# A change to a kernel

A Trainium2 kernel in raw Bass. Each change is traced through the code before it is run; then its result is given, and at the end why.

## The inputs

From the reference program:

~~~python
kernel_name = 'mk_xattn_ffn_d4_seqx_r8_612d60'
~~~

The reference program's inputs, by name, type and shape:

~~~text
x: float32 [8, 128, 128]
ctx_1024: float32 [8, 128, 128]
L0_xattn_wq_w: float32 [128, 128]
L0_xattn_wq_b: float32 [128]
L0_xattn_wk_w: float32 [128, 128]
L0_xattn_wk_b: float32 [128]
L0_xattn_wv_w: float32 [128, 128]
L0_xattn_wv_b: float32 [128]
L0_xattn_wo_w: float32 [128, 128]
L0_xattn_wo_b: float32 [128]
L0_ffn_Wg: float32 [128, 8]
L0_ffn_gamma: float32 [8, 128]
L0_ffn_beta: float32 [8, 128]
L0_ffn_W1: float32 [8, 128, 512]
L0_ffn_b1: float32 [8, 512]
L0_ffn_W2: float32 [8, 512, 128]
L0_ffn_b2: float32 [8, 128]
L1_xattn_Wk: float32 [128, 128]
L1_xattn_bk: float32 [128]
L1_xattn_Wv: float32 [128, 128]
L1_xattn_bv: float32 [128]
L1_xattn_Wq: float32 [16, 128, 128]
L1_xattn_bq: float32 [16, 128]
L1_xattn_Wo: float32 [2048, 128]
L1_xattn_bo: float32 [128]
L1_xattn_Wg: float32 [128, 512]
L1_xattn_bg: float32 [512]
L1_xattn_Wl: float32 [128, 512]
L1_xattn_bl: float32 [512]
L1_xattn_Wm: float32 [512, 128]
L1_xattn_bm: float32 [128]
L1_xattn_g1: float32 [128]
L1_xattn_b1: float32 [128]
L1_xattn_g2: float32 [128]
L1_xattn_b2: float32 [128]
L1_ffn_Wg: float32 [128, 16]
L1_ffn_bg: float32 [16]
L1_ffn_bias: float32 [16]
L1_ffn_W1: float32 [16, 128, 256]
L1_ffn_b1: float32 [16, 256]
L1_ffn_W2: float32 [16, 256, 128]
L1_ffn_b2: float32 [16, 128]
L2_xattn_Wq: float32 [128, 128]
L2_xattn_bq: float32 [128]
L2_xattn_Wk: float32 [128, 128]
L2_xattn_bk: float32 [128]
L2_xattn_Wv: float32 [128, 128]
L2_xattn_bv: float32 [128]
L2_xattn_Wo: float32 [128, 128]
L2_xattn_bo: float32 [128]
L2_ffn_router_w: float32 [8, 128]
L2_ffn_w_gate: float32 [8, 128, 512]
L2_ffn_w_up: float32 [8, 128, 512]
L2_ffn_w_down: float32 [8, 512, 128]
L3_xattn_w_sim: float32 [384]
L3_xattn_b_sim: float32 [1]
L3_xattn_W_qv: float32 [512, 128]
L3_xattn_b_qv: float32 [128]
L3_ffn_router_w: float32 [8, 128]
L3_ffn_router_b: float32 [8]
L3_ffn_w1: float32 [8, 128, 512]
L3_ffn_b1: float32 [8, 512]
L3_ffn_w2: float32 [8, 512, 128]
L3_ffn_b2: float32 [8, 128]
L3_ffn_gamma: float32 [128]
L3_ffn_beta: float32 [128]
~~~

## The kernel

This version passes the check below. Parts that the changes do not touch are left out, as marked.

~~~python
import concourse.bass as bass
from concourse import mybir
from contextlib import ExitStack
NB, P, D = 8, 128, 128
T = NB * P
H = 16
DH = D // H
E0, F0 = 8, 512
E1, F1 = 16, 256
E2, F2 = 8, 512
F3 = 512
FM = 512
# ... lines 13 to 31 left out
    for step in range(groups):
        for stage, positions, lag in order:
# ... lines 34 to 37 left out
def pipelined(eng, order, groups, iterations, close):
    for stage, n, back in stages(order, groups, True, False):
        stage(0, n)
    close()
    if iterations > 1:
        with eng.Fori(1, iterations) as it:
            for stage, n, back in stages(order, groups, True, True):
                stage(it - back, n)
            close()
    for stage, n, back in stages(order, groups, False, True):
        stage(iterations - 1, n)
    close()
class Steps:
    def __init__(self, eng, sem):
        self.eng, self.sem, self.n = eng, sem, 0
    def one(self):
        self.n += 1
        return 1
# ... lines 56 to 60 left out
def build(nc, x_in, ctx_in, ctxT_in, cols_in, rows_in, sq_in, w0_in, w1q_in, w1o_in, w1m_in, w1_in,
# ... lines 62 to 69 left out
    with ctx:
# ... lines 71 to 76 left out
        xnT = sb("xn_feat", [D, T])
        ctxT = sb("ctx_feat", [D, T])
        kT = sb("keys_feat", [D, T])
        qT = sb("queries_feat", [D, T])
        iv = sb("values_ctx", [P, NB, D])
        mv = sb("values_state", [P, NB, D])
        xm = iv
        ctx_tok = mv
        att = sb("att_tok", [P, NB, D])
# ... lines 86 to 109 left out
        hT = hT_all
        normed = scratch[:, 4:8, :].rearrange("p (s a) t -> p s (a t)", s=2)
        w_in = sb("weights_in", [P, 1024])
        w_hi = sb("weights_in_hi", [P, 2, 1024], F32R)
        w_lo = sb("weights_in_lo", [P, 2, 1024], F32R)
# ... lines 115 to 121 left out
        in_hi = sb("input_hi", [D, 2, T], F32R)
        in_lo = sb("input_lo", [D, 2, T], F32R)
# ... lines 124 to 198 left out
        def row(name):
            at, n = ROWS[name]
            return rows[:, at:at + n]
        def row_b(name):
            return row(name)[:, None, :].broadcast_to([P, NB, D])
        def w(name, i=0, n=None):
            at, size = SQS[name]
            return sq[:, at + i:at + i + (n or size)]
        banks = [ctx.enter_context(nc.psum_tensor(f"banks{i}", [P, 2, 512], F32)) for i in range(4)]
        bank = [banks[i // 2][:, i % 2, :] for i in range(8)]
# ... lines 209 to 231 left out
        norm_tok_ready = sem("norm_tok_ready")
        transposed = sem("transposed")
        feat_ready = sem("feat_ready")
# ... lines 235 to 283 left out
        input_ready = sem("input_ready")
# ... lines 285 to 288 left out
        w_in_ready = [sem("w_in_ready0"), sem("w_in_ready1")]
# ... lines 290 to 293 left out
        projected_act = sem("projected_act")
# ... lines 295 to 326 left out
        rows_wanted = sem("rows_wanted")
# ... lines 328 to 355 left out
        class FFN:
# ... lines 357 to 359 left out
            def w1(self, part, sub, fc):
                return part[:, sub, fc * P:(fc + 1) * P]
            def up(self, part, sub, fc):
# ... lines 363 to 370 left out
            def hidden_bank(self, n, k):
                return k % 3 if self.gated else (self.FC * n + k) % 4
# ... lines 373 to 379 stand in the diff
        class Experts(FFN):
# ... lines 381 to 387 stand in the diff
                self.sums_turned_at = (7, 1) if gated else (5, 1)
                self.cw_rows, self.turn_at, self.gamma = cw_rows, turn_at, gamma
                self.steps, self.plain = 2 * experts, plain
                self.new_from = self.plain // 2
                self.ring = 8 // self.FC
                self.lag = self.ring // 2
# ... lines 394 to 411 left out
            def hidden_bank(self, step, fc):
                k = step * self.FC + fc
                return k % 2 if self.gated else k % 4
# ... lines 415 to 421 stand in the diff
                k = step * self.FC + fc
                return self.at["hidden"] + (2 * k + (2 if up else 1) if self.gated else k + 1)
            def first_count(self, step, fc):
                return self.at["first"] + step * self.FC + fc + 1
            def gated_count(self, step, fc):
                return self.at["gated"] + step * self.FC + fc + 1
            def scaled_count(self, step, fc):
                return self.at["scaled"] + (step - self.plain) * self.FC + fc + 1
# ... lines 430 to 450 left out
        cw_rows1 = nc.dram_tensor("cw_rows1", [E1, T], F32).ap()
        cw_rows2 = nc.dram_tensor("cw_rows2", [E2, T], F32).ap()
        ffn0 = Experts(E0, F0, False, ACT.Relu, "b1_0", None, cw_rows0, 4, 2, "gamma0")
        ffn1 = Experts(E1, F1, False, ACT.Relu, "b1_1", ffn0, cw_rows1, 6, 3)
# ... lines 455 to 469 left out
        def _(sp):
# ... lines 471 to 482 left out
            def load_weights(source, f, sub):
# ... lines 484 to 486 left out
                sp.dma_start(w_in[:, 0:cut], source[:, 0:cut]).then_inc(w_in_loaded, 16)
                sp.wait_ge(w_out_free[sub], 1)
                sp.sem_inc(w_out_free[sub], -1)
                sp.dma_start(w_out[:, sub, 0:end - cut], source[:, cut:end]).then_inc(w_out_loaded[sub], 16)
            def load_mixed(source, f, meanwhile=None):
                cut, end = f.in_columns(), f.columns()
                def load_first(e):
                    sp.wait_ge(w_loaded_free, 1)
                    sp.sem_inc(w_loaded_free, -1)
                    sp.dma_start(w_in[:, 0:cut], source[e, :, 0:cut]).then_inc(w_in_loaded, 16)
                def load_second(e):
                    if e < 2:
                        sp.wait_ge(w_out_free[e], 1)
                        sp.sem_inc(w_out_free[e], -1)
                    elif e < f.new_from + 2:
                        sp.wait_ge(outputs_done, f.outputs_count(f.last_step(e - 2)))
                    else:
                        sp.wait_ge(w2_split, f.split_count(e - 2))
                    sp.dma_start(w_out[:, e % 2, 0:end - cut], source[e, :, cut:end])\
                        .then_inc(w_out_loaded[e % 2], 16)
# ... lines 507 to 514 left out
                for e in range(2):
                    load_first(e)
                    load_second(e)
                if meanwhile:
                    meanwhile()
# ... lines 520 to 527 stand in the diff
                sp.sem_inc(cw_stored, -16)
                load_wide(f.new_from)
# ... lines 530 to 537 stand in the diff
                    load_second(e)
                    if e >= f.new_from + 2:
# ... lines 540 to 561 left out
        def _(pool):
# ... lines 563 to 593 left out
            def inverse_roots(halves=(0, 1)):
                for half in halves:
                    four = slice(4 * half, 4 * half + 4)
                    pool.wait_ge(var_ready, 1)
                    pool.sem_inc(var_ready, -1)
                    pool.tensor_tensor(rstd[:, four], var_eps[:, four], neg_half[:, four], ALU.pow)\
                        .then_inc(rstd_ready, 1)
# ... lines 601 to 612 left out
            def low_first(e):
# ... lines 614 to 617 left out
                pool.sem_inc(w_in_ready[e], 1)
                pool.sem_inc(w_loaded_free, 1)
            def narrow_attention(prune):
                def spread_queries_keys(it, n):
# ... lines 622 to 634 left out
                    pool.tensor_copy(q_b_hi[:, at, :], qT[:, tok]).then_inc(st.sem, st.one())
# ... lines 636 to 678 left out
                def low_gates(it, n):
# ... lines 680 to 683 left out
                    pool.sem_inc(w_in_ready[0], 1)
# ... lines 685 to 706 left out
            def low_weights(lo, raw, hi, gamma):
                if gamma is not None:
                    pool.tensor_scalar(raw, raw, gamma, None, ALU.mult).then_inc(st.sem, st.one())
                    pool.wait_ge(st.sem, st.n)
                return pool.tensor_tensor(lo, raw, hi, ALU.subtract)
            def split_weights(f, sub, gamma=None):
                n = slice(0, f.in_columns())
                pool.wait_ge(w_in_loaded, 16)
                pool.sem_inc(w_in_loaded, -16)
                pool.wait_ge(w_in_free[sub], 1)
                pool.sem_inc(w_in_free[sub], -1)
                pool.tensor_scalar(w_hi[:, sub, n], w_in[:, n], 1.0 if gamma is None else gamma, None, ALU.mult)\
                    .then_inc(st.sem, st.one())
                pool.wait_ge(st.sem, st.n)
                low_weights(w_lo[:, sub, n], w_in[:, n], w_hi[:, sub, n], gamma).then_inc(st.sem, st.one())
                pool.wait_ge(st.sem, st.n)
                pool.sem_inc(w_in_ready[sub], 1)
                pool.sem_inc(w_loaded_free, 1)
                st.close()
            def mixed(f):
                def split_first(e):
                    n = slice(0, f.in_columns())
                    pool.wait_ge(w1_rounded, f.round_count(e))
                    low_weights(w_lo[:, e % 2, n], w_in[:, n], w_hi[:, e % 2, n],
                                col(f.gamma, e) if f.gamma else None).then_inc(st.sem, st.one())
                    pool.wait_ge(st.sem, st.n)
                    pool.sem_inc(w_in_ready[e % 2], 1)
# ... lines 734 to 748 left out
                def scale(s, fc):
                    (e, half), h = f.order[s], h_full[:, f.slot(s, fc), :]
                    pool.wait_ge(cw_wide_loaded[e % 2], f.wide_count(e))
# ... lines 752 to 759 stand in the diff
                    split_first(4)
                split_second(f.new_from)
                for s in range(f.plain, f.steps):
# ... lines 763 to 775 left out
            def mlp_rows():
                pool.wait_ge(rows_wanted, 1)
                pool.sem_inc(rows_wanted, -1)
                pool.tensor_tensor(mv[:, :, :], xm[:, :, :], row_b("bm1"), ALU.add).then_inc(rows_added, 1)
# ... lines 780 to 784 left out
            def wide_attention():
# ... lines 786 to 805 left out
                def mlp_weights(it, n):
# ... lines 807 to 819 left out
                    if n == 18:
                        pool.wait_ge(st.sem, st.n)
                        pool.sem_inc(w_in_ready[0], 1)
# ... lines 823 to 835 left out
            inverse_roots((0, 1, 1))
            mixed(ffn0)
            low_heads(wq1, wq_hi, wq_lo, 0, 1)
            inverse_roots((1,))
            wide_attention()
            inverse_roots((1,))
# ... lines 842 to 850 stand in the diff
            inverse_roots((1,))
            mixed(ffn2)
# ... lines 853 to 861 left out
            pool.wait_ge(rows_wanted, 1)
            pool.sem_inc(rows_wanted, -1)
# ... lines 864 to 872 left out
        def _(act):
            st = Steps(act, act_steps)
            def enter_halves(f, begun=False):
                def take(half):
                    act.wait_ge(transposed, 1)
# ... lines 878 to 888 stand in the diff
            def enter_narrow(prune):
                for half in range(2):
                    tokens = slice(half * 512, (half + 1) * 512)
                    act.wait_ge(keys_projected, 2 * prune + half + 1)
                    act.activation(in_hi[:, 0, tokens], bank[2 + half][:, :], ACT.Identity,
# ... lines 894 to 897 left out
            def take_state(half, at):
                act.wait_ge(transposed, 1)
                act.sem_inc(transposed, -1)
                act.activation(xnT[:, half * 512:(half + 1) * 512], bank[at][:, :], ACT.Copy).then_inc(feat_ready, 1)
# ... lines 902 to 919 left out
            def round_heads(raw, hi, k):
                act.activation(hi[k], head_group(raw, k), ACT.Copy).then_inc(attn_rounded, 1)
# ... lines 922 to 924 left out
            def enter_experts(half):
                act.wait_ge(transposed, 1)
                act.sem_inc(transposed, -1)
                tokens = slice(half * 512, (half + 1) * 512)
                act.activation(in_hi[:, 0, tokens], bank[6 + half][:, :], ACT.Copy).then_inc(input_hi_ready, 1)
            def take_router_tokens(half):
                act.wait_ge(transposed, 1)
                act.sem_inc(transposed, -1)
                act.activation(xnT[:, half * 512:(half + 1) * 512], bank[4 + 3 * half][:, :], ACT.Copy)\
                    .then_inc(feat_ready, 1)
            def evacuate_context_keys():
                for half in range(2):
                    act.wait_ge(projected_act, half + 1)
                    act.activation(kT[:, half * 512:(half + 1) * 512], bank[2 + half][:, :], ACT.Identity,
# ... lines 939 to 945 stand in the diff
                act.sem_inc(transposed, -1)
                tokens = slice(half * 512, (half + 1) * 512)
                act.activation(xnT[:, tokens], bank[4 + half][:, :], ACT.Copy).then_inc(feat_ready, 1)
                act.activation(in_hi[:, 0, tokens], bank[4 + half][:, :], ACT.Copy)\
                    .then_inc(input_hi_ready, 1)
            def wide_attention():
# ... lines 952 to 955 left out
                def round_headsT(it, n):
                    act.wait_ge(headsT_done, n + 1)
                    act.activation(headsT_hi[:, n % 2, :], bank[5][:, :], ACT.Copy).then_inc(headsT_hi_ready, 1)
                def queries(it, n):
# ... lines 960 to 969 left out
                def copy_sums(it, n):
                    act.wait_ge(wo_done, 1 + n // 16)
                    act.activation(y_wide, bank[6][:, :], ACT.Copy).then_inc(y_copied, 1)
                def exps(it, n):
# ... lines 974 to 978 left out
                            .then_inc(wide_probs_ready, 1)
                    act.activation(self_exp[:, n % 2, :], self_arg[:, n % 2, :], ACT.Exp)\
# ... lines 981 to 989 stand in the diff
                                (copy_sums, (15, 31), 6)], 32, 1, st.close)
            def router_exp():
# ... lines 992 to 1015 left out
            def mixed(f, before_sums=None):
# ... lines 1017 to 1025 left out
                def high_part(s, fc):
                    j = f.slot(s, fc)
                    act.wait_ge(weighted_ready, f.weighted_count(s, fc))
                    if f.gated:
                        act.activation(h_hi[:, j, :], bank[f.up_bank(s, fc)][:, :], ACT.Copy).then_inc(hi_ready, 1)
# ... lines 1031 to 1037 left out
                def round_first(e):
# ... lines 1039 to 1045 left out
                    else:
                        act.activation(w_hi[:, e % 2, n], w_in[:, n], ACT.Copy).then_inc(w1_rounded, 1)
                def round_second(e):
# ... lines 1049 to 1053 left out
                    act.activation(w2_hi[:, e % 2, n], w_out[:, e % 2, n], ACT.Copy).then_inc(w2_rounded, 1)
                def copy_weights():
                    for half in range(2):
                        act.wait_ge(cw_turned, f.at["turned"] + half + 1)
                        act.activation(cwT[0:f.E, half * 512:(half + 1) * 512],
                                       bank[f.turned[half]][0:f.E, :], ACT.Copy).then_inc(cw_rows_ready, 1)
                def copy_sums(half):
                    act.wait_ge(outputs_done, f.outputs_count(f.steps - 3 + 2 * half))
                    act.activation(y_feat[:, 4 * half:4 * half + 4, :], b4(f.sums[half]), ACT.Copy)\
                        .then_inc(sums_ready, 1)
                if f.gamma:
                    act.wait_ge(shift_ready, 2)
                for s in range(f.plain):
# ... lines 1067 to 1073 stand in the diff
                            tokens_in(1)
                        first_layer(s, fc)
                    if s in (2, 3):
# ... lines 1077 to 1083 stand in the diff
                    if f.gated:
                        for fc in range(4):
                            first_layer(s, fc)
                    elif f.FC == 2:
                        if s > f.plain:
# ... lines 1089 to 1115 left out
            act.activation(shift_copy, bank[3][:, :], ACT.Copy).then_inc(shift_copied, 1)
# ... lines 1117 to 1145 left out
            for g in range(2):
                act.wait_ge(x3_t, g + 1)
                act.activation(probT[:, 0, 4 * g:4 * g + 4, :], b4(g), ACT.Copy).then_inc(x3_te, 1)
            for g in range(2):
                act.wait_ge(x3_pv, g + 1)
                act.activation(kT[:, g * 512:(g + 1) * 512], bank[6 + g][:, :], ACT.Copy).then_inc(x3_pv_copied, 1)
# ... lines 1152 to 1154 left out
        def _(pe):
            def mm(o, l, rh, start=True, stop=True, **kw):
                return pe.matmul(o, l, rh, start=start, stop=stop, **kw)
            def keep_busy(at, products):
                for _ in range(products):
                    mm(bank[at][:, 0:P], ident[:, :], ident[:, :])
            def transpose_half(half, src, at):
                pe.wait_ge(norm_tok_ready, 1)
                pe.sem_inc(norm_tok_ready, -1)
# ... lines 1164 to 1169 left out
            def project(weight, src, at, halves=(0, 1), done=projected):
                for half in halves:
                    mm(bank[at + half][:, :], weight, src[:, half * 512:(half + 1) * 512])\
                        .then_inc(done, 1)
# ... lines 1174 to 1178 left out
            def split_products(o, left, right, start, stop):
                mm(o, left(LOW), right(HIGH), start=start, stop=False)
                mm(o, left(HIGH), right(LOW), start=False, stop=False)
                return mm(o, left(HIGH), right(HIGH), start=False, stop=stop)
# ... lines 1183 to 1188 left out
            def narrow_attention(prune):
# ... lines 1190 to 1198 left out
                def scores(it, n):
# ... lines 1200 to 1330 left out
            def wide_attention():
                def queries(it, n):
                    h, tokens = n % 16, slice(n // 16 * 512, n // 16 * 512 + 512)
                    if n % 16 == 0:
                        pe.wait_ge(input_ready, 1)
                        pe.sem_inc(input_ready, -1)
                    if n == 0:
                        pe.wait_ge(attn_split, 1)
                    elif n == 8:
                        pe.wait_ge(attn_split, 3)
                    split_products(bank[0][:, :], lambda part: head_part((wq_lo, wq_hi)[part], h),
                                   lambda part: (in_lo, in_hi)[part][:, 0, tokens], True, True)\
                        .then_inc(heads_q_done, 1)
                def turn_state(it, n):
                    transpose_half(1, xn, 5)
# ... lines 1346 to 1352 stand in the diff
                def own_sums(it, n):
                    if n == 0:
# ... lines 1355 to 1365 left out
                def scores(it, n):
# ... lines 1367 to 1408 left out
                        t = pe.transpose(b4(3)[:, i, :], y_wide[:, i * P:(i + 1) * P], ident[:, :])
                    t.then_inc(y_turned, 1)
# ... lines 1411 to 1446 stand in the diff
                        m.then_inc(h_done, 1)
                def output(half):
# ... lines 1449 to 1451 left out
                    keep_busy(6 + half if f.gated else 7, 4 + 5 * (half and f.gated))
# ... lines 1453 to 1456 left out
                    for t in range(4):
                        tokens = slice(t * P, (t + 1) * P)
# ... lines 1459 to 1474 left out
                if f.gated:
                    pe.wait_ge(feat_ready, 2)
                    pe.sem_inc(feat_ready, -2)
# ... lines 1478 to 1482 left out
                t.then_inc(sums_turned, 1)
            def mixed(f, b2, source, router):
# ... lines 1485 to 1497 stand in the diff
                    if e == 0:
                        pe.wait_ge(input_ready, 1)
                        pe.sem_inc(input_ready, -1)
                    tokens = slice(half * 512, (half + 1) * 512)
# ... lines 1502 to 1532 left out
                def routing():
                    pe.wait_ge(feat_ready, 2)
                    pe.sem_inc(feat_ready, -2)
                    route(router, f.E, xnT, f.logits)
                def turn_weights():
                    pe.wait_ge(cw_ready, 1)
                    pe.sem_inc(cw_ready, -1)
                    pe.wait_ge(logits_read, 1)
                    pe.sem_inc(logits_read, -1)
                    for half in range(2):
                        if f.gated and half == 1:
                            pe.wait_ge(outputs_read, f.read_count(0))
                        for i in range(4):
                            t = pe.transpose(b4(f.turned[half])[0:f.E, i, :], cw[:, 4 * half + i, 0:f.E],
                                             ident[:, :])
                        t.then_inc(cw_turned, 1)
                def plain_output(s):
                    e, half = f.order[s]
                    sub = e % 2
                    if half == 0:
                        pe.wait_ge(w_out_loaded[sub], 16)
                        pe.sem_inc(w_out_loaded[sub], -16)
                    if f.gated:
                        pe.wait_ge(gated_ready, f.gated_count(s, f.FC - 1))
                        if s in (1, 2):
                            pe.wait_ge(cw_rows_ready, f.at["turned"] + s)
                        if s == 3:
                            pe.wait_ge(outputs_read, f.read_count(1))
                    else:
                        pe.wait_ge(first_ready, f.first_count(s, f.FC - 1))
                        if s >= 2:
                            pe.wait_ge(outputs_read, f.read_count(s - 2))
                    for t in range(4):
                        for fc in range(f.FC):
                            m = mm(b4(f.plain_banks[s])[:, t, :], h_full[:, f.slot(s, fc), t * P:(t + 1) * P],
                                   f.w2(sub, fc), start=(fc == 0), stop=(fc == f.FC - 1))
                    m.then_inc(outputs_done, 1)
# ... lines 1570 to 1598 left out
                for s in range(f.steps + f.lag):
                    if s < f.steps:
                        hidden(s)
                    if s == 1 and f.gamma:
                        transpose_half(1, xn, 7)
                        plain_output(0)
                        pe.wait_ge(feat_ready, 2)
# ... lines 1606 to 1612 stand in the diff
                    if f.gamma and s == 2:
                        turn_weights()
# ... lines 1615 to 1628 stand in the diff
            pe.wait_ge(ctx_loaded, 16)
            project(w("wk0"), ctxT, 2, (0, 1), keys_projected)
            transpose_tiles(xn)
            pe.wait_ge(feat_ready, 1)
            pe.sem_inc(feat_ready, -1)
            project(w("wq0"), xnT, 6, (0,))
# ... lines 1635 to 1649 left out
            pe.wait_ge(feat_ready, 1)
            pe.sem_inc(feat_ready, -1)
# ... lines 1652 to 1660 left out
            pe.wait_ge(feat_ready, 1)
            pe.sem_inc(feat_ready, -1)
# ... lines 1663 to 1732 left out
        def _(dve):
            st = Steps(dve, dve_steps)
            def norm_stats(half, src, eps):
                batches = range(4 * half, 4 * half + 4)
                four = slice(4 * half, 4 * half + 4)
                dve.wait_ge(st.sem, st.n)
                for b in batches:
                    dve.bn_stats(stats[:, b, :], src[:, b, :]).then_inc(st.sem, st.one())
                dve.wait_ge(st.sem, st.n)
                for b in batches:
                    dve.bn_aggr(mean_var[:, b, :], stats[:, b, :]).then_inc(st.sem, st.one())
                dve.wait_ge(st.sem, st.n)
                dve.tensor_scalar(var_eps[:, four], mean_var[:, four, 1], eps, None, ALU.add)\
                    .then_inc(st.sem, st.one())
                dve.wait_ge(st.sem, st.n)
                dve.sem_inc(var_ready, 1)
            def norm_apply(half, src, dst, give=None, gamma=None, shift=None, meanwhile=None):
                batches = range(4 * half, 4 * half + 4)
                if gamma:
                    for b in batches:
                        dve.scalar_tensor_tensor(src[:, b, :], src[:, b, :], mean_var[:, b, 0:1],
                                                 row(gamma), ALU.subtract, ALU.mult)\
                            .then_inc(st.sem, st.one())
                    dve.wait_ge(st.sem, st.n)
                if meanwhile:
                    meanwhile()
                dve.wait_ge(rstd_ready, 1)
                dve.sem_inc(rstd_ready, -1)
                for b in batches:
                    if gamma:
                        dve.scalar_tensor_tensor(dst[:, b, :], src[:, b, :], rstd[:, b:b + 1], shift(b),
                                                 ALU.mult, ALU.add).then_inc(st.sem, st.one())
                    else:
                        dve.tensor_scalar(dst[:, b, :], src[:, b, :], mean_var[:, b, 0:1], rstd[:, b:b + 1],
                                          ALU.subtract, ALU.mult).then_inc(st.sem, st.one())
                dve.wait_ge(st.sem, st.n)
                if give:
                    dve.sem_inc(give, 1)
            def norm_half(half, src, dst, eps, *args):
                norm_stats(half, src, eps)
                norm_apply(half, src, dst, *args)
# ... lines 1774 to 1789 left out
            def split_keys(prune):
                for half in range(2):
                    tokens = slice(half * 512, (half + 1) * 512)
# ... lines 1793 to 1820 left out
            def narrow_attention(prune):
# ... lines 1822 to 1916 left out
                else:
                    pipelined(dve, [(inverse_sums, range(UNITS), 2), (maxima, range(UNITS), 0),
# ... lines 1919 to 1926 stand in the diff
                        dve.wait_ge(projected, 1)
                        dve.sem_inc(projected, -1)
                        dve.tensor_tensor(mv[:, 4 * half:4 * half + 4, :], b4(4 + half),
                                          row("bv1")[:, None, :].broadcast_to([P, 4, D]), ALU.add)\
                            .then_inc(state_values_ready, 1)
                def second_tokens(it, n):
                    split_input(1)
# ... lines 1934 to 1948 left out
                def weights(it, n):
# ... lines 1950 to 1959 left out
                def heads_out(it, n):
# ... lines 1961 to 1967 left out
                def residual(it, n):
# ... lines 1969 to 1973 left out
                    dve.tensor_tensor(att[:, four, :], xn[:, four, :], b4(3), ALU.add).then_inc(y_read, 1)
                    if n == 31:
                        dve.wait_ge(y_read, 2)
                def statistics(it, b):
                    dve.wait_ge(y_read, 1)
                    for i in (b, b + 1):
                        dve.bn_stats(stats[:, i, :], att[:, i, :]).then_inc(st.sem, st.one())
# ... lines 1981 to 1990 left out
                        dve.scalar_tensor_tensor(att[:, i, :], att[:, i, :], mean_var[:, i, 0:1], row("g1"),
                                                 ALU.subtract, ALU.mult).then_inc(st.sem, st.one())
                def scale(it, b):
# ... lines 1994 to 1997 left out
                    for i in (b, b + 1):
                        dve.scalar_tensor_tensor(xm[:, i, :], att[:, i, :], rstd[:, i:i + 1], row("be1"),
                                                 ALU.mult, ALU.add).then_inc(st.sem, st.one())
                    if b == 2:
# ... lines 2002 to 2011 stand in the diff
                dve.wait_ge(router_done, 1)
                dve.sem_inc(router_done, -1)
# ... lines 2014 to 2059 left out
            def split_input(half, src=xnT):
                tokens = slice(half * 512, (half + 1) * 512)
                dve.wait_ge(input_hi_ready, 1)
                dve.sem_inc(input_hi_ready, -1)
                dve.tensor_tensor(in_lo[:, 0, tokens], src[:, tokens], in_hi[:, 0, tokens],
                                  ALU.subtract).then_inc(input_ready, 1)
            def split_entry(half):
                tokens = slice(half * 512, (half + 1) * 512)
                dve.wait_ge(input_hi_ready, 1)
                dve.sem_inc(input_hi_ready, -1)
                dve.tensor_tensor(in_lo[:, 0, tokens], bank[6 + half][:, :], in_hi[:, 0, tokens],
                                  ALU.subtract).then_inc(input_ready, 1)
            def ffn(f, finish, between={}, before_last=None):
# ... lines 2073 to 2079 stand in the diff
                    dve.wait_ge(y_done, 1)
                    dve.sem_inc(y_done, -1)
                    if n % 2 == 1:
                        dve.sem_inc(w_out_free[n // 2], 1)
                    finish(2 * i + n // 2, n, b4(f.output_bank(n)))
                    dve.wait_ge(st.sem, st.n)
                    dve.sem_inc(y_free, 1)
# ... lines 2087 to 2094 stand in the diff
                    before_last(gate)
                    output(0, 1)
# ... lines 2097 to 2110 left out
            def mixed(f, biases, routed=None):
                def gate(s, fc):
                    dve.wait_ge(hidden_done, f.hidden_count(s, fc, True))
                    dve.wait_ge(first_ready, f.first_count(s, fc))
                    h = h_full[:, f.slot(s, fc), :]
                    dve.tensor_tensor(h, bank[f.up_bank(s, fc)][:, :], h, ALU.mult).then_inc(gated_ready, 1)
                def weigh(s, fc):
                    (e, half), h = f.order[s], h_full[:, f.slot(s, fc), :]
                    if f.gated:
                        up = bank[f.up_bank(s, fc)][:, :]
                        dve.wait_ge(hidden_done, f.hidden_count(s, fc, True))
                        dve.wait_ge(scaled_ready, f.scaled_count(s, fc))
                        dve.tensor_tensor(up, up, h, ALU.mult).then_inc(weighted_ready, 1)
                    else:
                        source = bank[f.hidden_bank(s, fc)][:, :]
# ... lines 2126 to 2140 left out
                def plain_output(s):
                    dve.wait_ge(outputs_done, f.outputs_count(s))
                    combine(*f.order[s], b4(f.plain_banks[s]))
                    dve.wait_ge(st.sem, st.n)
                    dve.sem_inc(outputs_read, 1)
# ... lines 2146 to 2227 left out
            norm_stats(1, x, 1e-5)
            split_input(0)
# ... lines 2230 to 2237 stand in the diff
                def gates():
                    gate(1, 1)
                    gate(1, 2)
                norm_apply(0, mv, x, None, "g2", x_of, gates)
                gate(1, 3)
                norm_stats(0, x, 1e-5)
                norm_apply(0, x, xn, norm_tok_ready)
# ... lines 2245 to 2269 left out
            def context_queries(g):
                tokens = slice(g * 512, (g + 1) * 512)
# ... lines 2272 to 2279 left out
            dve.sem_inc(rows_wanted, 1)
# ... lines 2281 to 2308 left out
            for g in range(2):
                tokens = slice(g * 512, (g + 1) * 512)
                dve.wait_ge(x3_pv_copied, g + 1)
                dve.tensor_tensor(normed[:, 0, tokens], xnT[:, tokens], kT[:, tokens], ALU.mult).then_inc(x3_feats, 1)
# ... lines 2313 to 2322 left out
            def split_tokens(half):
                tokens = slice(half * 512, (half + 1) * 512)
                dve.wait_ge(input_hi_ready, 1)
                dve.sem_inc(input_hi_ready, -1)
                dve.tensor_tensor(in_lo[:, 0, tokens], bank[ffn3.entry_bank(half)][:, :], in_hi[:, 0, tokens],
                                  ALU.subtract).then_inc(input_ready, 1)
# ... lines 2329 to 2373 left out
def kernel(**inputs):
# ... lines 2375 to 2382 left out
    def weights(a):
# ... lines 2384 to 2419 left out
    args = [nc.dram_tensor(k, v.shape, _mybir.dt.from_np(v.dtype), kind="ExternalInput").ap()
# ... lines 2421 to 2425 left out
~~~

## The check

Each version is built for the chip and then run in the instruction-level simulator with its race detector on. The run must end, and the outputs must be finite and agree with the reference within bounds. A version can fail by a data race, a semaphore race, a deadlock, NaN or inf, wrong values, a read of memory that it has not written, or a refusal by the build. The simulator fills memory that was never written with NaN and refuses most reads of bytes that still belong to an earlier tile.

## Change 1, to the kernel above

~~~diff
--- before.py
+++ after.py
@@ -373,7 +373,9 @@
             def second_half_at(self):
                 return (1, 0)
             def entry_bank(self, half):
-                return 7 if self.gated and self.E == 1 else self.output_bank(half)
+                return 7 if self.gated and self.E == 1 else 4 + 3 * half if self.FC == 2 else self.output_bank(half)
+            def up_bank(self, fc):
+                return 5 - fc % 3
             def output_bank(self, n):
                 return 6 + n % 2 if self.gated else 4 + n
         mlp1 = FFN(1, FM, True, ACT.Relu, "bg1", "bl1")
@@ -381,7 +383,7 @@
             def __init__(self, experts, width, gated, first, bias, before, cw_rows, plain, turn_at, gamma=None):
                 super().__init__(experts, width, gated, first, bias, None)
                 self.order = [divmod(s, 2) for s in range(2 * experts)]
-                if gamma or gated:
+                if gamma or self.FC == 2 or gated:
                     self.order[0:4] = [(0, 0), (1, 0), (0, 1), (1, 1)]
                 e = experts - 2
                 self.order[-4:] = [(e, 0), (e + 1, 0), (e, 1), (e + 1, 1)]
@@ -415,7 +417,7 @@
             def up_bank(self, step, fc):
                 return 2 + fc
             def second_half_at(self):
-                return (1, 0)
+                return (2, 0) if self.FC == 2 else (1, 0)
             def slot(self, step, fc):
                 return step % self.ring * self.FC + fc
             def hidden_count(self, step, fc, up=False):
@@ -520,8 +522,6 @@
                 load_first(2)
                 if not f.gamma:
                     load_first(3)
-                if not f.gamma and not f.gated:
-                    load_second(2)
                 sp.wait_ge(cw_rows_ready, f.at["turned"] + 2)
                 sp.dma_start(f.cw_rows, cwT[0:f.E, :]).then_inc(cw_stored, 16)
                 sp.wait_ge(cw_stored, 16)
@@ -530,8 +530,7 @@
                 load_wide(f.new_from + 1)
                 if f.gamma:
                     load_first(3)
-                if f.gamma or f.gated:
-                    load_second(2)
+                load_second(2)
                 load_second(3)
                 for e in range(4, f.E):
                     load_first(e)
@@ -752,8 +751,6 @@
                     pool.wait_ge(first_ready, f.first_count(s, fc))
                     pool.tensor_tensor(h, h, cw_wide[:, e % 2, half * 512:(half + 1) * 512], ALU.mult)\
                         .then_inc(scaled_ready, 1)
-                if not f.gamma and not f.gated:
-                    split_weights(f, 1)
                 split_first(2)
                 split_first(3)
                 if f.new_from > 2:
@@ -842,9 +839,11 @@
             mlp_rows()
             pool.memset(scratch[:, 8:10, :], 0.0).then_inc(st.sem, st.one())
             pool.wait_ge(st.sem, st.n)
-            inverse_roots((0, 0, 1))
+            inverse_roots((0,))
             split_weights(ffn1, 0)
-            inverse_roots((1,))
+            inverse_roots((0,))
+            split_weights(ffn1, 1)
+            inverse_roots((1, 1))
             mixed(ffn1)
             narrow_attention(True)
             split_weights(ffn2, 1)
@@ -878,11 +877,10 @@
                     act.sem_inc(transposed, -1)
                     tokens = slice(half * 512, (half + 1) * 512)
                     source = bank[f.entry_bank(half)][:, :]
+                    act.activation(xnT[:, tokens], source, ACT.Copy).then_inc(feat_ready, 1)
                     act.activation(in_hi[:, 0, tokens], source, ACT.Copy).then_inc(st.sem, st.one())
-                    act.activation(xnT[:, tokens], source, ACT.Copy).then_inc(st.sem, st.one())
                     act.wait_ge(st.sem, st.n)
                     act.sem_inc(input_hi_ready, 1)
-                    act.sem_inc(feat_ready, 1)
                 if not begun:
                     take(0)
                 return take
@@ -939,7 +937,7 @@
                                    bias=col("bk1")).then_inc(keys_ready, 1)
             def evacuate_state_keys(it, half):
                 act.wait_ge(projected_act, half + 3)
-                act.activation(qT[:, half * 512:(half + 1) * 512], bank[2 + half][:, :], ACT.Identity,
+                act.activation(qT[:, half * 512:(half + 1) * 512], bank[2 + 4 * half][:, :], ACT.Identity,
                                bias=col("bk1")).then_inc(keys_ready, 1)
             def take_tokens(it, half):
                 act.wait_ge(transposed, 1)
@@ -981,9 +979,9 @@
                         .then_inc(wide_probs_ready, 1)
                 def enter_mlp(it, n):
                     enter_halves(mlp1)
-                pipelined(act, [(take_tokens, (1,), 0), (enter_mlp, (0,), 35),
+                pipelined(act, [(enter_mlp, (0,), 35),
                                 (copy_probsT, range(32), 3), (exps, range(32), 2), (copy_own, range(32), 1),
-                                (queries, range(32), 0), (evacuate_state_keys, (1,), 0),
+                                (queries, range(32), 0), (take_tokens, (1,), 0), (evacuate_state_keys, (1,), 1),
                                 (lambda it, n: round_heads(wo1, wo_hi, 0), (2,), 0),
                                 (lambda it, n: round_heads(wq1, wq_hi, 1), (4,), 0),
                                 (lambda it, n: round_heads(wo1, wo_hi, 1), (6,), 0), (round_headsT, range(32), 4),
@@ -1067,7 +1065,7 @@
                     if f.gamma and s == 2:
                         take_router_tokens(1)
                         enter_experts(1)
-                    if s == 2:
+                    if s == (4 if f.FC == 2 else 2):
                         router_exp()
                     for fc in range(f.FC):
                         if tokens_in and (s, fc) == f.second_half_at():
@@ -1077,7 +1075,7 @@
                         round_first(s)
                     if s == 5:
                         round_first(4)
-                    if s == f.turn_at:
+                    if s == (5 if f.FC == 2 else f.turn_at):
                         copy_weights()
                 round_second(f.new_from)
                 for s in range(f.plain, f.steps):
@@ -1346,7 +1344,7 @@
                 def state_rest(it, n):
                     pe.wait_ge(feat_ready, 1)
                     pe.sem_inc(feat_ready, -1)
-                    project(w("wk1"), xnT, 2, (1,), projected_act)
+                    project(w("wk1"), xnT, 5, (1,), projected_act)
                     project_tok(w("wv1"), xnT, 4, (0,))
                     pe.wait_ge(keys_ready, 4)
                     project_tok(w("wv1"), xnT, 4, (1,))
@@ -1411,36 +1409,51 @@
                 def enter_mlp(it, n):
                     pe.wait_ge(wide_max_ready, 32)
                     transpose_half(0, iv, mlp1.entry_bank(0))
-                pipelined(pe, [(queries, range(32), 0), (turn_state, (0,), 0), (own_sums, range(32), 1),
+                def first_gates(it, n):
+                    pe.wait_ge(w_in_ready[0], 1)
+                    pe.sem_inc(w_in_ready[0], -1)
+                    pe.wait_ge(input_ready, 1)
+                    pe.sem_inc(input_ready, -1)
+                    mlp_gate(0, 0)
+                    mlp_gate(0, 1)
+                pipelined(pe, [(queries, range(32), 0), (turn_state, (0,), 1), (own_sums, range(32), 1),
                                (output, range(32), 6), (turn_heads, range(32), 4), (turn_own, range(32), 1),
                                (values, range(32), 3), (turn_sums, (15, 31), 7), (turn, range(32), 2),
-                               (scores, range(32), 0), (state_rest, (0,), 1), (enter_mlp, (0,), 34)],
+                               (scores, range(32), 0), (state_rest, (0,), 2), (enter_mlp, (0,), 34),
+                               (first_gates, (0,), 36)],
                           32, 1, lambda: None)
+            def mlp_gate(half, fc):
+                tokens = slice(half * 512, (half + 1) * 512)
+                return split_products(bank[mlp1.hidden_bank(half, fc)][:, :],
+                                      lambda part: mlp1.w1((w_lo, w_hi)[part], 0, fc),
+                                      lambda part: (in_lo, in_hi)[part][:, 0, tokens], True, True)
             def route(weight, experts, src, at=7):
                 for b in range(NB):
                     m = mm(bank[at][:, b * experts:(b + 1) * experts], src[:, b * P:(b + 1) * P], weight)
                 m.then_inc(router_done, 1)
             def ffn(f, source):
                 def hidden(half):
-                    if half == 0:
+                    if half == 0 and not f.gated:
                         pe.wait_ge(w_in_ready[0], 1)
                         pe.sem_inc(w_in_ready[0], -1)
-                    pe.wait_ge(input_ready, 1)
-                    pe.sem_inc(input_ready, -1)
+                    if half == 1 or not f.gated:
+                        pe.wait_ge(input_ready, 1)
+                        pe.sem_inc(input_ready, -1)
                     tokens = slice(half * 512, (half + 1) * 512)
                     for fc in range(f.FC):
                         if f.gated and fc == 3:
                             if half == 0:
-                                keep_busy(6, 5)
+                                keep_busy(6, 3)
                             pe.wait_ge(h_ready, 1)
                         at_bank = f.hidden_bank(half, fc)
-                        m = split_products(bank[at_bank][:, :],
-                                           lambda part: f.w1((w_lo, w_hi)[part], 0, fc),
-                                           lambda part: (in_lo, in_hi)[part][:, 0, tokens], True, True)
+                        if not f.gated or half == 1 or fc >= 2:
+                            m = split_products(bank[at_bank][:, :],
+                                               lambda part: f.w1((w_lo, w_hi)[part], 0, fc),
+                                               lambda part: (in_lo, in_hi)[part][:, 0, tokens], True, True)
                         if f.gated:
-                            if half == 0 and fc == 0:
+                            if half == 0 and fc == 2:
                                 pe.wait_ge(y_read, 2)
-                            m = split_products(bank[3 + at_bank][:, :],
+                            m = split_products(bank[f.up_bank(fc)][:, :],
                                                lambda part: f.up((w_lo, w_hi)[part], 0, fc),
                                                lambda part: (in_lo, in_hi)[part][:, 0, tokens],
                                                True, True)
@@ -1485,13 +1498,16 @@
                 def hidden(s):
                     e, half = f.order[s]
                     sub = e % 2
-                    if s == 0 and not f.gated and not f.gamma:
+                    if s == 0 and f.FC == 2:
                         transpose_half(0, source, f.entry_bank(0))
-                    if s == 1 and not f.gamma and not f.gated:
-                        keep_busy(6, 8)
+                        keep_busy(6, 12)
+                    if s == 2 and f.FC == 2:
+                        keep_busy(4, 14)
                         transpose_half(1, source, f.entry_bank(1))
-                    if s < 2 and not f.gamma and (s == 0 or not f.gated):
-                        keep_busy(0 if f.gated else 6, (16, 7)[s] if not f.gated else 3)
+                        routing()
+                        keep_busy(0, 2)
+                    if s == 0 and f.gated:
+                        keep_busy(0, 3)
                     if half == 0:
                         pe.wait_ge(w_in_ready[sub], 1)
                         pe.sem_inc(w_in_ready[sub], -1)
@@ -1606,7 +1622,7 @@
                         transpose_half(1, source, 7)
                         routing()
                         plain_output(1)
-                    elif s == 1:
+                    elif s == 1 and f.gated:
                         routing()
                     if f.gamma and s < 2:
                         continue
@@ -1615,14 +1631,17 @@
                         continue
                     if s == f.turn_at and f.gated:
                         turn_weights()
-                    if f.lag <= s < f.lag + f.plain:
+                    if f.FC == 2 and s == 5:
+                        turn_weights()
+                    if f.FC == 2 and s < f.lag + 4:
+                        for step in {1: (0, 1), 5: (2, 3)}.get(s, ()):
+                            plain_output(step)
+                    elif f.lag <= s < f.lag + f.plain:
                         plain_output(s - f.lag)
                     elif s >= f.lag + f.plain:
                         output(s - f.lag)
                     if f.FC == 2 and s == f.steps:
                         turn_sums(f, 0)
-                    if s == f.turn_at and not f.gated and not f.gamma:
-                        turn_weights()
             pe.wait_ge(consts_pe, 1)
             pe.sem_inc(consts_pe, -1)
             pe.wait_ge(sq_loaded, 16)
@@ -1919,8 +1938,6 @@
                                     (rest_queries, (0,), 0), (first_norm, (0,), 17), (second_stats, (0,), 18),
                                     (scale_out, range(1, UNITS, 2), 3),
                                     (copy_both, range(UNITS), 2), (first_output, (0,), 15)], UNITS, 1, st.close)
-            def mlp_norm(half, *args):
-                norm_half(half, att, xm, 1e-6, norm_tok_ready, "g1", lambda b: row("be1"), *args)
             def wide_attention():
                 def state_values(it, n):
                     for half in range(2):
@@ -2002,10 +2019,10 @@
                         dve.wait_ge(st.sem, st.n)
                         dve.sem_inc(norm_tok_ready, 1)
                 st.close()
-                pipelined(dve, [(heads_out, range(32), 4), (weights, range(32), 3), (state_values, (0,), 2),
+                pipelined(dve, [(heads_out, range(32), 4), (weights, range(32), 3), (state_values, (0,), 3),
+                                (lambda it, n: split_input(0), (0,), 35),
                                 (maxima, range(32), 1), (low_headsT, range(32), 4), (second_tokens, (0,), 2),
                                 (residual, (15, 31), 7),
-                                (lambda it, n: split_input(0), (0,), 37),
                                 (statistics, (0, 2), 23), (variance, (0,), 26), (centre, (0, 2), 27),
                                 (scale, (0, 2), 30)], 32, 1, st.close)
             def route(experts, biases, give=(), at=7):
@@ -2073,7 +2090,7 @@
                 def gate(half, fc):
                     dve.wait_ge(g_done, 1)
                     dve.sem_inc(g_done, -1)
-                    h, up = hT[:, half, fc, :], bank[3 + f.hidden_bank(half, fc)][:, :]
+                    h, up = hT[:, half, fc, :], bank[f.up_bank(fc)][:, :]
                     dve.scalar_tensor_tensor(h, up, col(f.up_bias, fc), h, ALU.add, ALU.mult)\
                         .then_inc(h_ready, 1)
                 def output(i, n):
@@ -2087,8 +2104,12 @@
                 order = [(output, range(4), 1)]
                 st.close()
                 if f.gated:
-                    for fc in range(f.FC):
-                        gate(0, fc)
+                    norm_stats(1, att, 1e-6)
+                    gate(0, 0)
+                    gate(0, 1)
+                    norm_apply(1, att, xm, norm_tok_ready, "g1", lambda b: row("be1"), lambda: gate(0, 2))
+                    dve.sem_inc(rows_wanted, 1)
+                    gate(0, 3)
                     split_input(1)
                     between[0]()
                     output(0, 0)
@@ -2230,8 +2251,6 @@
             copy_values(iv, 6, "bv1", context_values_copied)
             norm_apply(1, x, xn, norm_tok_ready)
             wide_attention()
-            mlp_norm(1)
-            dve.sem_inc(rows_wanted, 1)
             def first_block_norm(gate):
                 norm_stats(0, mv, 1e-6)
                 gate(1, 0)
~~~

### Trace

1. Hunks in order.
- `entry_bank`: FC==2 gets banks 4, 7. A new `FFN.up_bank(fc)` gives 5, 4, 3, 5.
- `order` for FC==2 begins (0,0),(1,0),(0,1),(1,1); `second_half_at` becomes (2,0).
- SP: `load_second(2)` is always after the cw store. Pool: `split_weights(ffn1, 1)` moves ahead of `mixed(ffn1)`.
- ACT `take`: the xnT copy comes first and raises `feat_ready` itself; the `in_hi` copy follows.
- State keys half 1 move from bank 3 to bank 6, with later lags.
- ACT `router_exp` moves to s=4 and `copy_weights` to s=5 for FC==2.
- PE: `first_gates` at lag 36, up banks, `hidden`, routing, and grouped plain outputs.
- DVE: state_values lag 3, split_input(0) lag 35, second-half norm moved into `ffn`.

2. State keys. PE runs `project(w("wk1"), xnT, 5, (1,), projected_act)`, which writes bank 5+1 = 6. ACT reads `bank[2 + 4 * half]` with half=1, also bank 6. The wait is `projected_act` 1+3 = 4. PE `state_rest` and the ACT evacuation both fall in step 2. PE then waits `keys_ready` 4 before writing bank 5. ACT ran `take_tokens` in step 1, so its second read of bank 5 precedes that increment on a FIFO engine. Output sums use bank 6 only from step 6. Numbers agree.

3. Could the pipeline lock? In step 1, PE `turn_state` transposes half 1 and ACT `take_tokens` takes it after `queries(1)`. DVE `second_tokens` is in step 2 and `state_values` in step 3, after PE step 2. At the tail, PE `enter_mlp` is step 34, ACT and DVE step 35, `first_gates` step 36. DVE runs `heads_out(31)` before `split_input(0)` in step 35, so PE `turn_heads(31)` is not held. No cycle shows in printed lines; the body of `weights` is left out.

4. `first_gates` takes `w_in_ready[0]` and `input_ready` once each. In `hidden(0)` those waits are skipped by `half == 0 and not f.gated` and `half == 1 or not f.gated`. Counts balance. Gates 0 and 1 go to banks 0 and 1; `enter_mlp` has already waited `wide_max_ready` 32. Up products for fc 0, 1, 2, 3 use banks 5, 4, 3, 5. Bank 3 holds the turned sums, and `y_read` 2 is now awaited at fc=2, which is the first write there. fc=3 waits `h_ready` 1, so banks 0 and 5 from fc=0 have been read. DVE `gate` uses the same `f.up_bank(fc)`.

5. The moved norm. DVE does `norm_stats(1, att, 1e-6)`, gates 0 and 1, then `norm_apply(1, att, xm, norm_tok_ready, "g1", lambda b: row("be1"), lambda: gate(0, 2))`. Positions match give, gamma, shift, meanwhile. Pool has `inverse_roots((1,))` directly after `wide_attention()`, then `mlp_rows()`, which waits for the `rows_wanted` raised after the norm. PE must put its half-1 transpose after `hidden(0)`; that line is left out. ACT takes half 1 at (1,0), which fits.

6. Pool roots. Formerly the halves were 0, 0, 1, a split, then 1. Now they are 0, split, 0, split, 1, 1. Five calls become the same four values 0, 0, 1, 1 (correction: four before as well). The second split needs `w_in_loaded` from SP, and `w_loaded_free` is raised by the first split. Nothing is lost: the split removed from `mixed` is the one added.

7. ffn1 steps. FC=2, ring 4, lag 2, plain 6. Plain outputs run at s=1 (steps 0, 1), s=5 (2, 3), s=6 (4), s=7 (5); `output(6)` runs at s=8. Slots: step 4 reuses step 0, done at s=1; step 6 reuses step 2, done at s=5. `keep_busy(0, 2)` at s=2 writes bank 0, read by ACT in step 0. It follows `routing()`, whose `feat_ready` 2 comes from ACT after steps 0 and 1, since second_half_at is (2,0). ACT is FIFO, so the read is over. `f.logits` and `f.plain_banks` for ffn1 are left out.

8. ffn1 cw chain: routing at s=2, `router_exp` at ACT s=4, turn at PE s=5, `copy_weights` at ACT s=5. `load_second(2)` on SP now follows the cw store. It feeds `round_second(f.new_from)` = expert 3, or expert 2 at s<6 through order, and experts 0 and 1 fill the first four steps. Plain step 4 is expert 2 at PE s=6, after turn_weights at s=5. No wait runs backwards.

9. Now `take`. Formerly both copies finished (`act.wait_ge(st.sem, st.n)`) before `feat_ready` rose. Now the xnT copy alone raises it, while the `in_hi` copy still has to read the same `source` bank. Does any PE code write that bank after only `feat_ready`? For mlp1, `hidden(1)` waits `input_ready`, which follows the `in_hi` copy. That closes mlp1.

10. ffn2, gated, FC=4. Its entry banks are `6 + n % 2`: 6 and 7, so half 1 uses bank 7, if it enters through `enter_halves`, as its second_half_at (1,0) suggests (that call is left out). PE at s=1 does `elif s == 1 and f.gated: routing()`, waits `feat_ready` 2 and writes `f.logits`. With ring 2 and lag 1, `plain_output(0)` follows in the same s=1. The `input_ready` of half 1 is taken only at e==0, half 1, which is s=2. It cannot order s=1.

11. Which banks are these? Gated hidden tiles hold banks 0 and 1, and `return 2 + fc` holds 2 to 5, so logits and plain outputs live in 6 and 7. `plain_output(0)` waits nothing about logits, so its bank must differ from `f.logits`. The two together are therefore {6, 7}, and one of them is bank 7.
If logits are in 7, the eight route matmuls start as soon as the xnT copy ends, while ACT starts `act.activation(in_hi[:, 0, tokens], source, ACT.Copy)` on bank 7. If plain output 0 is in 7, it waits, besides `w_out_loaded[sub]`, only `gated_ready` for step 0, which ACT fed before take(1). Only an unprinted DVE order, with split_input(1) ahead of gate(0,3), could save that case. The Trainium skill's PSUM page says a TensorE write against a ScalarE read of one bank and quadrant is a collision, with no stall. The removed pairing of increments was the ordering.

12. Weighing. Banks, counts and pipelines of the visible moves close. The early `feat_ready` leaves a bank 7 write by PE unordered with ACT's second read in ffn2, and likewise in ffn1 if its logits sit in 7. The deduction rests on bank counting and on ffn2 entering by `enter_halves`, both partly unseen. The forecast is a PSUM race, with passing still possible.

Verdict before the run: it fails with a data race (chance of passing: 38 in 100).

### Result

The version deadlocked.

~~~text
DeadlockException: Deadlock detected!
simulate(): machine quiescent with 6 timeline(s) still parked — deadlock:
  Core 0: ACT waits for SP, SP waits for ACT.
  Core 0: ACT is stuck at I-2394 (EventSemaphore, just before kernel.py:1045): w_in_loaded (Sem109) is 0 and must be >= 16. SP I-162 (DMACopy, kernel.py:498) would add 16, but comes 7 instructions after I-151, where SP is stuck; 20 more instructions would add to it.
  Core 0: SP is stuck at I-151 (DMACopy, kernel.py:526): cw_rows_ready (Sem222) is 2 and must be >= 4. ACT I-2398 (Activation, kernel.py:1056) would add 1, but comes 2 instructions after I-2394, where ACT is stuck; 3 more instructions would add to it.
  Core 0: PL is stuck at I-859 (TensorTensor, kernel.py:710): w1_rounded (Sem212) is 8 and must be >= 9. ACT I-2396 (Activation, kernel.py:1045) would add 1, but comes 1 instruction after I-2394, where ACT is stuck; 17 more instructions would add to it.
  Core 0: PE is stuck at I-5977 (EventSemaphore, just before kernel.py:1155): w_out_loaded0 (Sem111) is 0 and must be >= 16. SP I-157 (DMACopy, kernel.py:507) would add 16, but comes 4 instructions after I-151, where SP is stuck; 11 more instructions would add to it.
  Core 0: DVE is stuck at I-10020 (EventSemaphore, just before kernel.py:2150): cw_wide_loaded1 (Sem225) is 48 and must be >= 64. SP I-154 (DMACopy, kernel.py:515) would add 16, but comes 2 instructions after I-151, where SP is stuck; 9 more instructions would add to it.
~~~

## Trying a fix

ACT waits at `round_first` for `w_in_loaded` 16 and SP waits at the store of `cwT` for `cw_rows_ready` 4; PL, PE and DVE wait behind them. In `ffn1`, SP issues `load_first(2)` and `load_first(3)`, then needs both `copy_weights` copies before it reaches `load_first(4)`. ACT now runs `round_first(4)` and `copy_weights` in the same step 5, with the rounding first. Each therefore needs the other. The line `if s == (5 if f.FC == 2 else f.turn_at):` set this off: `turn_at` 3 had put the copies before step 5. A repair must put the copies first. Swapping the two tests does so and keeps the late turn; advancing `load_first(4)` on SP would instead disturb the load order.

~~~diff
--- before.py
+++ after.py
@@ -1074,8 +1074,8 @@
                     if s in (2, 3):
                         round_first(s)
+                    if s == (5 if f.FC == 2 else f.turn_at):
+                        copy_weights()
                     if s == 5:
                         round_first(4)
-                    if s == (5 if f.FC == 2 else f.turn_at):
-                        copy_weights()
                 round_second(f.new_from)
                 for s in range(f.plain, f.steps):
~~~

ACT can copy the turned weights, because PE turns them at its step 5, before the plain output where it was parked. SP then stores them, loads the wide rows and second weights 2 and 3, and reaches `load_first(4)`. No count changes, and `round_first(2)` and `round_first(3)` keep their places. The remaining risk is the early `feat_ready` in `take`: in `ffn2`, which the deadlock likely hid, it may leave a bank 7 race. Chance of passing: 66 in 100.

The patched version passed the check.

The run confirms that with `copy_weights()` ahead of `round_first(4)` the deadlock is gone and the whole version ends with correct values; the patched version was not run on a chip. The patch cures the fault. It gives up nothing of the change: the late turn stays, and with SP's order as it stands expert 4's weights could not arrive before the copies anyway. The try's "must" is too strict: by the printed lines, issuing `load_first(4)` ahead of SP's wait for the copies would open the cycle too, at the price of a changed load order. The forecast's bank 7 race did not show, so the early `feat_ready` stays.

## Why change 1 failed

Two in-order streams that each hold, further down, what the other awaits cannot move. ACT and SP each run in program order, so the order of the two tests at s=5 decides the case.

Before the change, ffn1's `turn_at` of 3 put `copy_weights()` two steps ahead of `round_first(4)`, so the order of the tests within one trip did not matter. A chip would hang too (not run): the Trainium skill's TensorE page gives ScalarE a strict FIFO, and its hang guide names unsatisfiable semaphore waits.

The trace in hindsight. Step 8 went wrong. It noted `copy_weights` at "ACT s=5" and closed with "No wait runs backwards", after following the cw chain, `load_second(2)` and the second-layer weights. It never listed what else ACT does at s=5, though `if s == 5:` / `round_first(4)` stands directly above the moved call. Step 8 also misnamed a reader: `load_second(2)` loads expert 2, a plain expert, while `round_second(f.new_from)` takes expert 3, which `load_second(3)` loads. Step 6's "Five calls" is no count of the code: two `inverse_roots` calls became three, with the four values that it names.

Steps 9 to 12 forecast a bank 7 race. The patched version keeps the early `feat_ready`, and it passed with the race detector on. Step 11 overlooked that in ffn2 `routing()` follows `hidden(1)`, whose chunk 2 reuses bank 0 by `return k % 2 if self.gated`. Reuse needs ACT's `first_layer(1, 0)`, which follows `tokens_in(1)` and its `act.wait_ge(st.sem, st.n)`. That likely orders the pair; the reuse wait is not printed. `plain_output(0)` at s=1 also follows `hidden(1)`, so an unprinted DVE order was not the only thing that could save that case. Step 12's mention of ffn1 rested on a logits bank that is not printed. The simulator pass does not settle it for a chip.

To carry over. When a producer call moves later in its engine's stream, list every wait of that engine that it now comes behind, and check whether the stream that supplies each one is itself waiting, directly or through others, for the moved call.
